# A change to a kernel

A Trainium2 kernel in raw Bass. Each change is traced through the code before it is run; then its result is given, and at the end why.

## The inputs

The reference program's inputs, by name, type and shape:

~~~text
x: float32 [3125, 160]
src: int32 [100000]
dst: int32 [100000]
edge_attr_3: float32 [100000, 3]
edge_attr_4: float32 [100000, 4]
edge_attr_64: float32 [100000, 64]
edge_attr_8: float32 [100000, 8]
node_vec1: float32 [3125, 1]
L0_gnn_Wsc0: float32 [64, 64]
L0_gnn_Wsc1: float32 [32, 32]
L0_gnn_Wl1_0: float32 [64, 64]
L0_gnn_Wl1_1: float32 [32, 32]
L0_gnn_Wfc1: float32 [8, 64]
L0_gnn_Wfc2: float32 [64, 64]
L0_gnn_Wfc3: float32 [64, 192]
L0_gnn_Wl2_s: float32 [96, 64]
L0_gnn_Wl2_v: float32 [96, 32]
L0_gnn_Wa: float32 [96, 1]
L1_gnn_W_skip0: float32 [64, 96]
L1_gnn_W_skip1: float32 [32, 32]
L1_gnn_W_nl0: float32 [64, 64]
L1_gnn_W_nl1: float32 [32, 32]
L1_gnn_W_fc1: float32 [64, 64]
L1_gnn_W_fc2: float32 [64, 224]
L1_gnn_W_out_s: float32 [96, 96]
L1_gnn_W_out_v: float32 [128, 32]
~~~

## The kernel

This version passes the check below. Parts that the changes do not touch are left out, as marked.

~~~python
from contextlib import ExitStack
import concourse.bass as bass
from concourse import mybir
from concourse.alu_op_type import AluOpType as ALU
F32 = mybir.dt.float32
I32 = mybir.dt.int32
ACT = mybir.ActivationFunctionType
AX = mybir.AxisListType
N, E = 3125, 100000
FT = 5
P = 128
NT = -(-N // P)
NP = NT * P
NC = NT // FT
assert NT % FT == 0
S, V = 64, 32
D = S + 3 * V
G = 4
NGRP = -(-E // (P * G))
NGRP += NGRP % 2
TILES = NGRP * G
EP = TILES * P
GE = G * P
WIN = 24
W8 = 8
SWEEP = -(-(N + 1) // W8)
ACCW = max(NP, N + WIN, SWEEP * W8 + WIN)
FEAT = 320
NTAB = 4
ZROWS = -(-(N + P) // (NGRP // 2))
TROWS = NGRP // 2 * ZROWS
OW = 96 + 96
GW = S + 5 * V
# ... lines 34 to 40 stand in the diff
RP = 112
RT = TILES // RP
assert RP * RT == TILES
NPAIR = TILES // 2
AHEAD = 3 * FT + 1
RING5 = 4
EPS = 1e-5
def since(eng, sem, count):
    if not isinstance(count, int) or count > 0:
        eng.wait_ge(sem, count)
# ... lines 51 to 55 left out
    first = min(-(-first // unroll) * unroll, total)
# ... lines 57 to 65 left out
def idle_matmuls(pe, bank, square, count, times=4):
    for _ in range(count):
        pe.matmul(bank, square, square.unsqueeze(1).to_broadcast([P, times, P]), start=True, stop=True)
# ... lines 69 to 72 left out
def gnn_kernel(nc, t, out):
    top = ExitStack()
    with top:
        def sb(ctx, name, shape, dt=F32):
            return ctx.enter_context(nc.sbuf_tensor(name, shape, dt))
        def pb(ctx, name, shape, dt=F32):
            return ctx.enter_context(nc.psum_tensor(name, shape, dt))
        def sem(ctx, name):
            return ctx.enter_context(nc.semaphore(name))
        src_f = sb(top, "src_f", [P, TILES])
        rel_f = sb(top, "rel_f", [P, TILES])
        dst_f = sb(top, "dst_f", [P, TILES])
        src_i = sb(top, "src_i", [P, TILES], I32)
        pad_off = sb(top, "pad_off", [P, TILES])
        base_i = sb(top, "base_i", [P, NGRP], I32)
        tile_i = sb(top, "tile_i", [P, TILES], I32)
        slot_f = sb(top, "slot_f", [P, NGRP])
        slot_rel = sb(top, "slot_rel", [P, NGRP])
        lane_f = sb(top, "lane_f", [P, 1])
        pos4 = sb(top, "pos4", [P, 4, WIN])
# ... lines 93 to 95 left out
        f1 = sb(top, "f1", [P, NT, D])
        xres = sb(top, "xres", [P, NT, D])
        a_col = sb(top, "a_col", [P, NT])
        a2_col = sb(top, "a2_col", [P, NT])
        win_ok = sb(top, "win_ok", [P, 1], I32)
        mv = sb(top, "mv", [P, NT, 2])
        rstd = sb(top, "rstd", [P, NT])
        ntmp = sb(top, "ntmp", [P, 2, NT])
# ... lines 104 to 117 left out
        with ExitStack() as cs:
# ... lines 119 to 121 left out
            c1, c1p = ExitStack(), ExitStack()
            base_f = sb(c1, "base_f", [P, NGRP])
            dst_i = sb(c1, "dst_i", [P, TILES], I32)
            slot_i = sb(c1, "slot_i", [P, NGRP], I32)
            lane_i = sb(c1, "lane_i", [P, 1], I32)
            cidx_i = sb(c1, "cidx_i", [P, 1], I32)
            cidx_f = sb(c1, "cidx_f", [P, 1])
            quad = sb(c1, "quad", [P, 4])
            mask4 = sb(c1, "mask4", [P, 4])
            posw = sb(c1, "posw", [P, WIN])
            tile_f = pad_off
            ones = sb(c1, "ones", [P, P])
            ext = sb(c1, "ext", [P, 6])
            w_s = sb(c1, "w_s", [S, 2, S])
            w_v = sb(c1, "w_v", [96, 2, 96])
            w_s2 = sb(c1, "w_s2", [S, 2, S])
            w_v2 = sb(c1, "w_v2", [96, 2, 96])
            xt = sb(c1, "xt", [P, 2, NP])
            xt_s, xt_v = xt[0:S, 0, :], xt[0:96, 1, :]
# ... lines 141 to 156 stand in the diff
            zeroed, dv, rdv, win_set, src_set = (sem(cs, n) for n in ("zeroed", "dv", "rdv", "win_set", "src_set"))
            dsq_done, droot_done = sem(cs, "dsq_done"), sem(cs, "droot_done")
            c2 = ExitStack()
            w1 = sb(c2, "w1", [16, P])
            w2 = sb(c2, "w2", [P, P])
            w3 = sb(c2, "w3", [P, 192])
# ... lines 163 to 167 left out
            gat = sb(c2, "gat", [P, 4, G, D])
            pos = sb(c2, "pos", [P, WIN])
            ohot = sb(c2, "ohot", [P, G, W8])
            sel = sb(c2, "sel", [P, 2, G, W8, 4])
            place = sb(c2, "place", [P, 2, 4, WIN])
# ... lines 173 to 176 left out
            ps_h1w, ps_h2w = (pb(c2, n, [P, 512]) for n in ("ps_h1", "ps_h2"))
            ps_h1, ps_h2 = ps_h1w[:, 0:256], ps_h2w[:, 0:256]
            ps_w = [pb(c2, f"ps_w{i}", [P, G, 256]) for i in range(2)]
            ps_p = pb(c2, "ps_p", [P, 512])
            ps_gw = pb(c2, "ps_g", [P, 2, 256])
# ... lines 182 to 198 left out
            bst = sb(c3, "bst", [P, NT, 6])
# ... lines 200 to 205 left out
            alpha = sb(c3, "alpha", [P, NT])
# ... lines 207 to 211 left out
            ps_r = [pb(c3, f"ps_r{i}", [P, 512]) for i in range(3)]
            ps_x = [pb(c3, f"ps_x{i}", [P, 4, P]) for i in range(2)]
# ... lines 214 to 246 left out
            gacc = sb(c4, "gacc", [P, D])
            gtmp = sb(c4, "gtmp", [P, 4, V])
            gfeat = sb(c4, "gfeat", [P, 3, P])
            ps_x4 = pb(c4, "ps_x4", [P, G, 512])
            ps_w4 = pb(c4, "ps_w4", [P, 2, 512])
            ps_o = pb(c4, "ps_o", [P, 2, 256])
            ps_d = pb(c4, "ps_d", [P, 2, 256])
# ... lines 254 to 267 left out
            upd = sb(c4, "upd", [P, 2, FT, D])
            bst5 = sb(c4, "bst5", [P, NT, 6])
            shift = sb(c4, "shift", [P, NT])
            orow = f1
            ps_so = [ps_x4[:, 2 * i:2 * i + 2, 0:FT * 96].rearrange("p h (a f) -> p h a f", a=FT) for i in range(2)]
            tin_a, tin_b = ([sem(cs, f"tin_{n}{i}") for i in range(NC)] for n in "ab")
# ... lines 274 to 281 left out
            def _(sp):
                def load_hot(g, r):
                    since(sp, hot4_done, g - 1)
                    sp.dma_start(dst_bc[:, r, :], t["hot_dst"][bass.ds(g, 1), :, :].squeeze(0)).then_inc(hot_in[r], 16)
                    sp.dma_start(dir_bc[:, r, :], t["hot_dir"][bass.ds(g, 1), :, :].squeeze(0)).then_inc(hot_in[r], 16)
                def load_edges(g, r):
                    sp.dma_start(ea64[:, r, :], t["ea64"][bass.ds(g, 1), :, :].squeeze(0)).then_inc(ea_in[r], 16)
                def load_src(g, r):
                    since(sp, same_done, g - 1)
# ... lines 291 to 316 stand in the diff
                    sp.dma_start(w2[S * h:S * h + S, S * h:S * h + S], t["L0_gnn_Wfc2"]).then_inc(w_in, 16)
                    sp.dma_start(w3raw[S * h:S * h + S, :], t["L0_gnn_Wfc3"]).then_inc(w_in, 16)
                sp.dma_start(y[:, :, :], t["ea4"]).then_inc(y_in, 16)
                def load_ea8(u, r):
# ... lines 321 to 327 stand in the diff
                    sp.wait_ge(dirs_ready, 1)
                    for a in range(RT):
                        sp.dma_start(sh_rows[:, a, 1:4, :], dirs[:, a, :, :]).then_inc(sh_out, 16)
                def spread_dirs(j):
                    sp.dma_start(t["hot_dir"][bass.ds(j * 2, 2), :, :].rearrange("g (k n c) e -> (g k) n (c e)", k=G, c=4),
                                 t["sh_rows"][bass.ds(j * 2 * G, 2 * G), :, :].rearrange("k c e -> k (c e)").unsqueeze(1)
                                 .to_broadcast([2 * G, W8, 4 * P])).then_inc(hot_out, 16)
                def load(u, j, r):
# ... lines 336 to 341 left out
                    if r == 0:
# ... lines 343 to 345 left out
                        sp.dma_start(t["hot_dst"][two, :, :].rearrange("g (k n) e -> (g k) n e", k=G),
                                     t["dst_rows"][two, :, :].rearrange("g k e -> (g k) e").unsqueeze(1)
                                     .to_broadcast([2 * G, 32, P])).then_inc(hot_out, 16)
# ... lines 349 to 366 left out
                for c in range(3):
                    q = slice(V * c, V * c + V)
# ... lines 369 to 377 left out
                for c in range(3):
                    q = slice(V * c, V * c + V)
# ... lines 380 to 382 left out
                for h in range(2):
                    q = slice(S * h, S * h + S)
                    sp.dma_start(wf1[q, q], t["L1_gnn_W_fc1"]).then_inc(w_in4, 16)
                    for c, at, lo, n in WF2_PARTS:
                        sp.dma_start(wf2[q, c, at:at + n], t["L1_gnn_W_fc2"][:, lo:lo + n]).then_inc(w_in4, 16)
# ... lines 388 to 394 left out
                for u in range(NT):
                    m, at = divmod(u, FT)
                    if u == AHEAD:
                        sp.wait_ge(r_ready, NT)
# ... lines 399 to 407 left out
                sp.wait_ge(y_out[0], 16 * (-(-NC // 2)))
                sp.wait_ge(y_out[1], 16 * (NC // 2))
                for r in range(3):
                    sp.wait_ge(feat_out[r], 16 * len(range(r, NT, 3)))
# ... lines 412 to 452 left out
                sp.wait_ge(o_out, 16 * NC)
            @block.gpsimd
            def _(pool):
                pool.memset(w_v[:, :, :], 0.0).then_inc(w_zero, 1)
# ... lines 457 to 460 left out
                pool.iota(lane_i[:, :], pattern=[[0, 1]], base=0, channel_multiplier=1).then_inc(lane_ok, 1)
                pool.iota(quad[:, :], pattern=[[1, 4]], base=0, channel_multiplier=0,
                          allow_small_or_imprecise_dtypes=True).then_inc(lane_ok, 1)
                pool.iota(posw[:, :], pattern=[[1, WIN]], base=P, channel_multiplier=0,
                          allow_small_or_imprecise_dtypes=True).then_inc(lane_ok, 1)
                for k in range(2):
                    pool.iota(rank_i[:, k:k + 1], pattern=[[0, 1]], base=(191 + k) << 23,
                              channel_multiplier=-(1 << 23)).then_inc(lane_ok, 1)
                pool.iota(pos[:, :], pattern=[[1, WIN]], base=0, channel_multiplier=0,
                          allow_small_or_imprecise_dtypes=True).then_inc(lane_ok, 1)
# ... lines 471 to 478 left out
                pool.wait_ge(f_out, 16 * NC)
                def gather(u, j, r):
# ... lines 481 to 485 left out
                    for k in range(G):
                        at = r % 4 * G + k
# ... lines 488 to 502 left out
                for u in range(NT):
# ... lines 504 to 508 left out
                    pool.tensor_copy(fst[:, r, 0, 96:FW].rearrange("p (c u) -> p c u", c=3)[:, :, 0:V],
                                     row[:, S:D].rearrange("p (c u) -> p c u", c=3))
                    pool.tensor_copy(fst[:, r, 1:4, 0:V], row[:, S:D].rearrange("p (c u) -> p c u", c=3))
# ... lines 512 to 522 left out
                def scatter(u, j, r):
# ... lines 524 to 527 left out
                    for k in range(2):
                        pool.indirect_dma_start(
                            out=t["tabs"][into[k]],
                            out_offset=bass.IndirectOffsetOnAxis(ap=sidx[:, r, k:k + 1], axis=0),
                            in_=summed[:, r, k, 0:OW], in_offset=None, compute_op=ALU.add,
# ... lines 533 to 539 left out
                def root5(m):
                    chunk = slice(m * FT, (m + 1) * FT)
                    first, var, scale, tmp = ntmp[:, 0, chunk], ntmp[:, 1, chunk], rstd[:, chunk], shift[:, chunk]
                    pool.wait_ge(lv5, m + 1)
                    link6(pool.tensor_tensor(first, var, a2_col[:, chunk], ALU.pow))
                    link6(pool.tensor_tensor(tmp, first, first, ALU.mult))
                    link6(pool.tensor_tensor(tmp, tmp, var, ALU.mult))
                    link6(pool.tensor_scalar(tmp, tmp, -0.5, 1.5, ALU.mult, ALU.add))
                    link6(pool.tensor_tensor(scale, first, tmp, ALU.mult))
                    link6(pool.tensor_tensor(tmp, mv[:, chunk, 0], scale, ALU.mult))
                    pool.tensor_scalar(tmp, tmp, -1.0, None, ALU.mult).then_inc(shift_done, 1)
                pool.memset(a2_col[:, :], -0.5).then_inc(half_set, 1)
                pool.wait_ge(half_set, 1)
                for m in range(NC):
                    root5(m)
            @block.scalar
            def _(act):
# ... lines 557 to 579 stand in the diff
                act.wait_ge(w_in, 16 * 6)
                act.activation(w3[:, :], w3raw[:, :], ACT.Copy, scale=1.0 / 8.0).then_inc(w3_ok, 1)
                def collect(u, r):
                    act.wait_ge(part_ready, u + 1)
                    since(act, agg_done, u - 1)
                    act.activation(parts[:, r % 2, :], ps_p[:, 0:FEAT], ACT.Copy).then_inc(part_done, 1)
                def gelus(u, j, r):
                    act.wait_ge(h1_ready, u + 1)
                    since(act, h2_ready, u - 1)
                    act.activation(h1[:, r % 2, :], ps_h1[:, :], ACT.Gelu_apprx_tanh,
                                   scale=8.0 ** -0.5).then_inc(g1_done, 1)
# ... lines 591 to 595 left out
                    act.activation(h2[:, r % 2, :], ps_h2[:, :], ACT.Gelu_apprx_tanh,
                                   scale=1.0 / 8.0).then_inc(g2_done, 1)
                    if r % 4 == 0 and runs(u + 4, NGRP):
                        since(act, prod_done, u - 8)
                        act.activation(gidx[:, (r // 4 + 1) % 4, :], src_i[:, bass.ds(u * G + 4 * G, 4 * G)],
                                       ACT.Copy).then_inc(gidx_done, 1)
# ... lines 602 to 611 left out
                act.activation(r_s[0:S, 0, :], r_raw[0:S, 0, 0:65], ACT.Copy, scale=inv).then_inc(r_ok, 1)
                act.activation(r_s[96:P, 1, :], r_raw[96:P, 1, 0:65], ACT.Copy, scale=inv * 3.0 ** -0.5).then_inc(r_ok, 1)
                for c in range(3):
                    act.activation(r_v[S:P, 1 + c, V * c:V * c + V], r_raw[S:P, 3, 0:V], ACT.Copy, scale=inv).then_inc(r_ok, 1)
                act.activation(r_v[0:96, 0, :], r_raw[0:96, 2, :], ACT.Copy, scale=inv).then_inc(r_ok, 1)
# ... lines 617 to 619 left out
                def out_rows(u):
                    m, at = divmod(u, FT)
                    act.wait_ge(y_ready, u + 1)
                    if at == 0 and m >= 2:
                        act.wait_ge(y_out[m % 2], 16 * (m // 2))
                    act.activation(f1[:, u, 0:D], ps_y[u % 2][:, 0:D], ACT.Copy)
                    act.activation(skrow[:, m % 2, at, :], ps_y[u % 2][:, D:D + OW], ACT.Copy).then_inc(y_done, 1)
                def root(m):
                    tiles = slice(m * FT, (m + 1) * FT)
# ... lines 629 to 631 left out
                for c, square in enumerate((nrm[:, 0, :], nrm[:, 1, :], rel_f[:, :])):
                    act.activation(square, sh[:, :, c], ACT.Square).then_inc(square_done, 1)
                root(0)
                for m in range(NC):
                    for u in range(m * FT, (m + 1) * FT):
# ... lines 637 to 639 left out
                        act.activation(xt2_v[:, u % 2, :], ps_x[u % 2][0:96, 1, :], ACT.Copy).then_inc(xt2_done, 1)
# ... lines 641 to 650 left out
                act.activation(ro_s[0:V, :], ro_raw[0:V, 0, :], ACT.Copy, scale=inv * 3.0 ** -0.5).then_inc(ro_ok, 1)
                act.activation(ro_s[V:S, :], ro_raw[V:S, 0, :], ACT.Copy, scale=inv).then_inc(ro_ok, 1)
                act.activation(ro_s[S:P, :], ro_raw[S:P, 0, :], ACT.Copy, scale=inv).then_inc(ro_ok, 1)
                for k in range(2):
                    for q in range(4):
                        cross = q == 3 or (k == 1 and q == 1)
                        act.activation(ro_v[V * q:V * q + V, k, :], ro_raw[V * q:V * q + V, 1 + k, :], ACT.Copy,
                                       scale=inv * (2.0 ** -0.5 if cross else 1.0)).then_inc(ro_ok, 1)
# ... lines 659 to 668 left out
                def step(s, j, r):
# ... lines 670 to 674 left out
                    if runs(u, NPAIR):
                        act.wait_ge(o_ready, u + 1)
                        since(act, d_ready, u - 1)
                        act.activation(msg[:, ur % 2, :, 0:96], ps_o[:, :, 0:96], ACT.Copy).then_inc(os_done, 1)
                    u, uj, ur = lagged(s, j, r, 2, 4)
                    if runs(u, NPAIR):
# ... lines 681 to 683 left out
                        act.activation(summed[:, ur, :, :], ps_d[:, :, 0:LW], ACT.Copy).then_inc(sum_done, 1)
# ... lines 685 to 690 left out
                def normalise(m):
                    act.wait_ge(shift_done, m + 1)
                    for u in range(m * FT, (m + 1) * FT):
                        act.activation(orow[:, u, :], orow[:, u, :], ACT.Identity, scale=rstd[:, u:u + 1],
                                       bias=shift[:, u:u + 1]).then_inc(on_done, 1)
                act.activation(shift[:, 0:1], rstd[:, 0:1], ACT.Sigmoid)
                for m in range(NC + 1):
                    if m < NC:
# ... lines 699 to 706 left out
            def window_sums(pe, part, at, r, ready):
                v0, v1 = 2 * S, 2 * S + 96
                for c in range(3):
                    pe.matmul(ps_g[r][V * c:V * c + V, 72:96], part[:, v0 + V * c:v0 + V * c + V], at[:, 0, :],
                              start=True, stop=True)
                for c in range(3):
                    pe.matmul(ps_g[r][96:P, 72:96], part[:, v1 + V * c:v1 + V * c + V], at[:, 1 + c, :],
                              start=c == 0, stop=c == 2)
                for h in range(2):
                    last = pe.matmul(ps_g[r][S * h:S * h + S, 0:72], part[:, S * h:S * h + S],
                                     at[:, h:h + 3, :].rearrange("p c w -> p (c w)"), start=True, stop=True)
                last.then_inc(ready, 1)
            @block.tensor
            def _(pe):
                pe.wait_ge(consts, 1)
                idle_matmuls(pe, ps_warm[:, :], ones[:, :], 5)
# ... lines 723 to 739 stand in the diff
                pe.wait_ge(f_ready, NT)
                pe.wait_ge(res_ready, NT)
                pe.wait_ge(w_in, 16 * 6)
                pe.wait_ge(w3_ok, 1)
                def layer1(u, r, j):
                    pe.wait_ge(ea8_in[r], 16 * (j + 1))
# ... lines 746 to 800 left out
                def nodes():
                    def update(u):
                        since(pe, xp_done, u - 2)
                        here = slice(u * P, u * P + P)
# ... lines 805 to 811 left out
                    def turn(u):
# ... lines 813 to 815 left out
                        pe.transpose(ps_x[u % 2][0:96, 1, :], xres[:, u, S:D], ident[:, :]).then_inc(tr_done, 1)
# ... lines 817 to 844 left out
                def second_layer(gather):
# ... lines 846 to 854 left out
                    def step(s, j, r):
# ... lines 856 to 858 left out
                        if runs(s, NPAIR):
                            pe.wait_ge(relu_done, j * 2 + r // 2 + 1)
                            since(pe, feat_done, s)
                            at = slice(P * (r % 2), P * (r % 2) + P)
# ... lines 863 to 899 left out
                def sweep_gather(g, r, turn):
                    for k in range(G):
# ... lines 902 to 904 left out
                        with pe.Fori(0, NT) as b:
                            settled(pe, goh_done, q * NT + b + 1, passed_g)
                            pe.transpose(ps_x4[:, 2, 3 * P:4 * P], goh[:, :], ident[:, :]).then_inc(gt_ready, 1)
                            settled(pe, goht_done, q * NT + b + 1, passed_g)
                            pe.matmul(ps_x4[:, 3, 0:D], goht[:, :], f1[:, bass.ds(b, 1), 0:D].squeeze(1),
# ... lines 910 to 938 left out
                for m in range(NC):
# ... lines 940 to 942 left out
                    for n, part in enumerate((tsum[:, m % 2, :, :], tabs[:, m % RING5, 2, :, :], tabs[:, m % RING5, 3, :, :])):
# ... lines 944 to 947 left out
                                             start=n == 0, stop=n == 2)
                    last.then_inc(so_ready, 1)
            @block.vector
            def _(dve):
                done = [0]
                def first(ins):
# ... lines 954 to 998 stand in the diff
                dve.wait_ge(zeroed, 2)
                dve.wait_ge(y_in, 16)
                rowed = [0]
                def linkr(ins):
                    rowed[0] += 1
                    ins.then_inc(rdv, 1)
# ... lines 1005 to 1010 left out
                def row_sums():
                    linkr(dve.tensor_tensor(dsq, dsq, dtmp, ALU.add))
                    linkr(dve.tensor_tensor(dtmp, dirs[:, :, 2, :], dirs[:, :, 2, :], ALU.mult))
                def row_last():
                    dve.tensor_tensor(dsq, dsq, dtmp, ALU.add).then_inc(dsq_done, 1)
# ... lines 1016 to 1021 left out
                def row_factor():
                    linkr(dve.tensor_scalar(dtmp, dtmp, -0.5 * 3.0 ** 0.5, 1.5 * 3.0 ** 0.5, ALU.mult, ALU.add))
                    linkr(dve.tensor_tensor(dinv, dinv, dtmp, ALU.mult))
                def row_dirs():
                    dve.tensor_tensor(dirs, dirs, dinv.unsqueeze(2).to_broadcast([RP, RT, 3, P]),
                                      ALU.mult).then_inc(dirs_ready, 1)
                def select(u, r, rel, count):
                    since(dve, sel_ready, count - 1)
                    dve.tensor_tensor(ohot[:, :, :], pos[:, 0:W8].unsqueeze(1).to_broadcast([P, G, W8]),
                                      rel.unsqueeze(2).to_broadcast([P, G, W8]), ALU.is_equal).then_inc(hot_done, 1)
                    dve.wait_ge(hot_done, count)
                    dve.tensor_tensor(sel[:, r, :, :, :], ohot[:, :, :].unsqueeze(3).to_broadcast([P, G, W8, 4]),
                                      y[:, bass.ds(u * G, G), :].unsqueeze(2).to_broadcast([P, G, W8, 4]),
                                      ALU.mult).then_inc(sel_ready, 1)
                def positions(r, slot):
                    dve.tensor_scalar(place[:, r, :, :], pos4[:, :, :], slot, None, ALU.is_equal).then_inc(place_ready, 1)
                def products(u, j, r):
# ... lines 1039 to 1041 left out
                    dve.tensor_tensor(feats[:, h, :, 0:2 * S].rearrange("p k (a s) -> p k a s", a=2),
                                      ps_w[h][:, :, 0:2 * S].rearrange("p k (a s) -> p k a s", a=2),
                                      gat[:, r, :, 0:S].unsqueeze(2).to_broadcast([P, G, 2, S]), ALU.mult)
                    gv = gat[:, r, :, S:D].rearrange("p k (c u) -> p k c u", c=3)
                    for to, at in ((2 * S, 2 * S), (2 * S + 96, 2 * S + V)):
                        last = dve.tensor_tensor(feats[:, h, :, to:to + 96].rearrange("p k (c u) -> p k c u", c=3),
                                                 ps_w[h][:, :, at:at + V].unsqueeze(2).to_broadcast([P, G, 3, V]),
                                                 gv, ALU.mult)
                    last.then_inc(prod_done, 1)
                def add_window(r, base):
                    for acc, at, n in ((acc_a, 0, 3), (acc_b, 72, 1)):
                        part = acc[:, :, bass.ds(base, WIN)]
# ... lines 1054 to 1085 left out
                def general():
                    positions(0, lane_f[:, 0:1])
                    def step(u, j, r):
# ... lines 1089 to 1100 left out
                        dve.tensor_copy(dcur[:, :], dst_f[:, bass.ds(u * G, G)]).then_inc(cur_done, 1)
                        with dve.Fori(0, SWEEP) as n:
# ... lines 1103 to 1108 left out
                            dve.tensor_scalar(dcur[:, :], dcur[:, :], float(-W8), None, ALU.add).then_inc(cur_done, 1)
                    steps(dve, NGRP, step, 12, 4)
                def nodes():
# ... lines 1112 to 1119 left out
                    def updated(u):
                        here, ps = xres[:, u, :], ps_r[u % 3]
                        dve.wait_ge(r_ready, u + 1)
                        dve.tensor_tensor(alpha[:, u:u + 1], ps[:, S:S + 1], a2_col[:, u:u + 1], ALU.mult).then_inc(al_done, 1)
# ... lines 1124 to 1126 left out
                        dve.scalar_tensor_tensor(here[:, S:D], ps[:, 65:161], alpha[:, u:u + 1], here[:, S:D],
                                                 ALU.mult, ALU.add).then_inc(xp_done, 1)
                        dve.wait_ge(xp_done, u + 1)
                        dve.bn_stats(bst[:, u, :], here).then_inc(bs_done, 1)
                    def squares():
                        dve.wait_ge(square_done, 3)
                        link(dve.tensor_tensor(nrm[:, 0, :], nrm[:, 0, :], nrm[:, 1, :], ALU.add))
                        dve.tensor_tensor(nrm[:, 0, :], nrm[:, 0, :], rel_f[:, :], ALU.add).then_inc(sq_done, 1)
# ... lines 1135 to 1146 left out
                    for m in range(NC):
# ... lines 1148 to 1155 left out
                        dve.tensor_scalar(ntmp[:, 1, tiles], mv[:, tiles, 1], EPS, None, ALU.add).then_inc(ln_var, 1)
# ... lines 1157 to 1159 left out
                        for u in chunk:
                            dve.tensor_scalar(xres[:, u, :], xres[:, u, :], mv[:, u, 0:1], rstd[:, u:u + 1],
                                              ALU.subtract, ALU.mult).then_inc(x1_done, 1)
                    parts[NC - 2]()
                def second_layer(sweep):
                    def window_hot(g, r, turn):
                        dve.wait_ge(hot_in[r], 32 * (turn + 1))
                        since(dve, x_ready, g - 1)
                        dve.scalar_tensor_tensor(hot[:, r, :], dst_bc[:, r, :], slot_f[:, bass.ds(g, 1)], dir_bc[:, r, :],
                                                 ALU.is_equal, ALU.mult).then_inc(hot4_done, 1)
                    def equal(g, r, turn):
                        dve.wait_ge(sb_in[r], 16 * (turn + 1))
                        since(dve, d_ready, 2 * (g - 1))
                        dve.tensor_tensor(same[:, r, :, :], src_bc[:, r, :, :],
                                          src_f[:, bass.ds(g * G, G)].unsqueeze(2).to_broadcast([P, G, P]),
                                          ALU.is_equal).then_inc(same_done, 1)
# ... lines 1176 to 1182 left out
                    def finish(u, r):
# ... lines 1184 to 1188 left out
                        dve.tensor_tensor(msg[:, r % 2, :, 96:OW], ps_o[:, :, 128:224],
                                          ash[:, :, :, :].rearrange("p k c u -> p k (c u)"), ALU.add).then_inc(ov_done, 1)
                    def target(u, r):
# ... lines 1192 to 1196 left out
                        dve.tensor_tensor(sidx[:, r, :], moved[:, r % 2, :], src_f[:, two], ALU.add).then_inc(sidx_done, 1)
# ... lines 1198 to 1226 left out
                def sweep(g):
                    for k in range(G):
# ... lines 1229 to 1232 left out
                        dve.tensor_copy(gcur[:, :], dst_f[:, bass.ds(q, 1)]).then_inc(gcur_done, 1)
                        with dve.Fori(0, NT) as b:
                            settled(dve, gcur_done, q * (NT + 1) + b + 1, passed_g)
                            dve.tensor_scalar(goh[:, :], lane[:, :], gcur[:, 0:1], None, ALU.is_equal).then_inc(goh_done, 1)
# ... lines 1237 to 1240 left out
                            dve.tensor_scalar(gcur[:, :], gcur[:, :], float(-P), None, ALU.add).then_inc(gcur_done, 1)
# ... lines 1242 to 1256 left out
                        dve.scalar_tensor_tensor(gacc[:, 0:V], v[1], y[1], gtmp[:, 3, :], ALU.mult, ALU.add).then_inc(gstep, 1)
                        settled(dve, gstep, q * 2 + 2, passed)
                        dve.scalar_tensor_tensor(gfeat[:, 0, 0:V], v[2], y[2], gacc[:, 0:V],
                                                 ALU.mult, ALU.add).then_inc(gfeat_done, 1)
# ... lines 1261 to 1276 left out
                def pair(m):
                    dve.wait_ge(tin_a[m], 32)
                    since(dve, so_ready, m - 1)
                    dve.tensor_tensor(tsum[:, m % 2, :, :], tabs[:, m % RING5, 0, :, :], tabs[:, m % RING5, 1, :, :],
                                      ALU.add).then_inc(pair_done, 1)
                def update5(m):
# ... lines 1283 to 1286 left out
                    dve.tensor_tensor(upd[:, r, :, S:D].rearrange("p a (c u) -> p a c u", c=3),
                                      so[:, 1, :, :].rearrange("p a (c u) -> p a c u", c=3),
                                      sg[:, r, :, S:96].unsqueeze(2).to_broadcast([P, FT, 3, V]), ALU.mult).then_inc(upd_done, 1)
                    dve.wait_ge(upd_done, m + 1)
                    dve.tensor_tensor(orow[:, chunk, 0:S], xres[:, chunk, 0:S], upd[:, r, :, 0:S], ALU.add)
                    dve.tensor_tensor(orow[:, chunk, S:D].rearrange("p a (u c) -> p a c u", c=3),
                                      xres[:, chunk, S:D].rearrange("p a (c u) -> p a c u", c=3),
                                      upd[:, r, :, S:D].rearrange("p a (c u) -> p a c u", c=3), ALU.add).then_inc(res_done, 1)
# ... lines 1295 to 1301 left out
                    dve.tensor_scalar(ntmp[:, 1, chunk], mv[:, chunk, 1], EPS, None, ALU.add).then_inc(lv5, 1)
# ... lines 1303 to 1309 left out
def layer_norm_scale(dve, link, ntmp, rstd, root_ready, tiles, turn):
    root, var, scale = ntmp[:, 0, tiles], ntmp[:, 1, tiles], rstd[:, tiles]
# ... lines 1312 to 1318 left out
    first = -(-max(lag + 2, head) // unroll) * unroll
# ... lines 1320 to 1375 left out
~~~

## The check

Each version is built for the chip and then run in the instruction-level simulator with its race detector on. The run must end, and the outputs must be finite and agree with the reference within bounds. A version can fail by a data race, a semaphore race, a deadlock, NaN or inf, wrong values, a read of memory that it has not written, or a refusal by the build. The simulator fills memory that was never written with NaN and refuses most reads of bytes that still belong to an earlier tile.

## Change 1, to the kernel above

~~~diff
--- before.py
+++ after.py
@@ -34,7 +34,7 @@
 FW = 288
 LW = OW + 1
 ROWS_IN, ROWS_FROM, ROWS_ROOT, ROWS_OUT, CATCH_UP = 2, 4, 9, 14, 16
-RESIDUAL_AT = 15
+LOADS_AT = 15
 CHUNK = (0, 32, 160)
 WF2_PARTS = ((0, 0, 160, 32), (0, 32, 0, 64), (1, 0, 64, 96), (1, 96, 192, 32),
              (2, 0, 128, 32), (2, 32, 192, 32), (2, 64, 128, 32), (2, 96, 192, 32))
@@ -141,16 +141,14 @@
             dirs = xt[0:RP, 0, 0:RT * 3 * P].rearrange("p (a c e) -> p a c e", a=RT, c=3)
             dsq, dinv, dtmp = (xt[0:RP, 1, k * RT * P:(k + 1) * RT * P].rearrange("p (a e) -> p a e", a=RT) for k in range(3))
             frow = sb(c1, "frow", [P, NC, FT, D])
-            ps_n = [pb(c1p, f"ps_n{i}", [P, 512]) for i in range(4)]
-            ps_c = [pb(c1p, f"ps_c{i}", [P, 512]) for i in range(2)]
+            ps_n = [pb(c1p, f"ps_n{i}", [P, 512]) for i in range(6)]
             ps_e = pb(c1p, "ps_e", [P, 512])
             ps_warm = pb(c1p, "ps_warm", [P, 512])
             c1p.close()
             idx_in, tile_in, src_in, lane_ok = (sem(cs, n) for n in ("idx_in", "tile_in", "src_in", "lane_ok"))
             dirs_in, dirs_ready, sh_out = (sem(cs, n) for n in ("dirs_in", "dirs_ready", "sh_out"))
-            wl_in, ws_in, wn_scaled = (sem(cs, n) for n in ("wl_in", "ws_in", "wn_scaled"))
-            x_in, a_in = sem(cs, "x_in"), sem(cs, "a_in")
-            xt_in = [sem(cs, f"xt_in{i}") for i in range(NC)]
+            wn_in, wn_scaled, a_in = (sem(cs, n) for n in ("wn_in", "wn_scaled", "a_in"))
+            x_in = [sem(cs, f"x_in{i}") for i in range(NC)]
             f_out = sem(cs, "f_out")
             consts, ext_done, cnt_ps = (sem(cs, n) for n in ("consts", "ext_done", "cnt_ps"))
             n_ready, f_ready, res_ready = (sem(cs, n) for n in ("n_ready", "f_ready", "res_ready"))
@@ -291,26 +289,24 @@
                     sp.dma_start(src_bc[:, r, :, :].rearrange("p k e -> p (k e)"),
                                  t["src_rows"][bass.ds(g, 1), :].to_broadcast([P, GE])).then_inc(sb_in[r], 16)
                 sp.wait_ge(w_zero, 1)
-                sp.dma_start(w_s[:, 0, :], t["L0_gnn_Wl1_0"]).then_inc(wl_in, 16)
+                sp.dma_start(w_s[:, 0, :], t["L0_gnn_Wl1_0"]).then_inc(wn_in, 16)
+                sp.dma_start(w_s[:, 1, :], t["L0_gnn_Wsc0"]).then_inc(wn_in, 16)
                 for c in range(3):
-                    sp.dma_start(w_v[V * c:V * c + V, 0, V * c:V * c + V], t["L0_gnn_Wl1_1"]).then_inc(wl_in, 16)
+                    for k, name in enumerate(("L0_gnn_Wl1_1", "L0_gnn_Wsc1")):
+                        sp.dma_start(w_v[V * c:V * c + V, k, V * c:V * c + V], t[name]).then_inc(wn_in, 16)
                 for m in range(NC):
                     here = slice(m * FT * P, (m + 1) * FT * P)
-                    sp.dma_start(xt_s[:, here], t["xt"][0:S, here]).then_inc(xt_in[m], 16)
+                    sp.dma_start(xt_s[:, here], t["xt"][0:S, here]).then_inc(x_in[m], 16)
                 sp.dma_start(dst_i[:, :], t["dst_col"]).then_inc(idx_in, 16)
                 sp.dma_start(base_i[:, :], t["dst_first"][0:1, :].to_broadcast([P, NGRP])).then_inc(idx_in, 16)
                 sp.dma_start(tile_i[:, :], t["tile_first"][0:1, :].to_broadcast([P, TILES])).then_inc(tile_in, 16)
                 for k in range(G):
                     sp.dma_start(slot_i[32 * k:32 * k + 32, :],
                                  t["slot_first"][k:k + 1, :].to_broadcast([32, NGRP])).then_inc(tile_in, 16)
-                sp.dma_start(w_s[:, 1, :], t["L0_gnn_Wsc0"]).then_inc(ws_in, 16)
-                for c in range(3):
-                    sp.dma_start(w_v[V * c:V * c + V, 1, V * c:V * c + V], t["L0_gnn_Wsc1"]).then_inc(ws_in, 16)
                 sp.dma_start(src_i[:, :], t["src_col"]).then_inc(src_in, 16)
-                sp.wait_ge(n_ready, RESIDUAL_AT)
+                sp.wait_ge(n_ready, LOADS_AT)
                 ea3_rows = t["ea3_rows"].rearrange("(a p) c e -> p a c e", p=RP)
                 sh_rows = t["sh_rows"].rearrange("(a p) c e -> p a c e", p=RP)
-                sp.dma_start(xres[:, :, :], t["x_rows"]).then_inc(x_in, 16)
                 sp.wait_ge(w_zero, 3)
                 for h in range(2):
                     sp.dma_start(w1[8 * h:8 * h + 8, S * h:S * h + S], t["L0_gnn_Wfc1"]).then_inc(w_in, 16)
@@ -321,7 +317,7 @@
                     since(sp, h1_ready, u - 1)
                     sp.dma_start(ea8[:, r, :], t["ea8"][:, bass.ds(u * 256, 256)]).then_inc(ea8_in[r], 16)
                 def load_rows():
-                    sp.wait_ge(n_ready, 2 * NT)
+                    sp.wait_ge(n_ready, NT)
                     for a in range(RT):
                         sp.dma_start(dirs[:, a, :, :], ea3_rows[:, a, :, :]).then_inc(dirs_in, 16)
                 def store_rows():
@@ -557,23 +553,21 @@
                 act.dma_start(a_col[:, :], t["a_col"]).then_inc(a_in, 16)
                 for m in range(NC):
                     here = slice(m * FT * P, (m + 1) * FT * P)
-                    act.dma_start(xt_v[:, here], t["xt"][S:D, here]).then_inc(xt_in[m], 16)
-                act.wait_ge(wl_in, 16 * 4)
-                act.activation(w_s2[:, 0, :], w_s[:, 0, :], ACT.Copy, scale=1.0 / 8.0).then_inc(wn_scaled, 1)
-                act.activation(w_v2[:, 0, :], w_v[:, 0, :], ACT.Copy, scale=float(V) ** -0.5).then_inc(wn_scaled, 1)
+                    act.dma_start(xt_v[:, here], t["xt"][S:D, here]).then_inc(x_in[m], 16)
+                    act.dma_start(xres[:, m * FT:(m + 1) * FT, :], t["x_rows"][:, m * FT:(m + 1) * FT, :]).then_inc(x_in[m], 16)
+                act.wait_ge(wn_in, 16 * 8)
+                act.activation(w_s2[:, :, :], w_s[:, :, :], ACT.Copy, scale=1.0 / 8.0).then_inc(wn_scaled, 1)
+                act.activation(w_v2[:, :, :], w_v[:, :, :], ACT.Copy, scale=float(V) ** -0.5).then_inc(wn_scaled, 1)
                 act.wait_ge(a_in, 16)
                 for u in range(NT):
                     m, at = divmod(u, FT)
                     act.wait_ge(n_ready, u + 1)
-                    act.activation(frow[:, m, at, :], ps_n[u % 4][:, 0:D], ACT.Copy,
+                    act.activation(frow[:, m, at, :], ps_n[u % 6][:, 0:D], ACT.Copy,
                                    scale=a_col[:, u:u + 1]).then_inc(f_ready, 1)
                     if at == FT - 1:
                         act.wait_ge(f_ready, u + 1)
                         act.dma_start(tile_rows(t["f0"], m),
                                       frow[:, m, :, :]).then_inc(f_out, 16)
-                act.wait_ge(ws_in, 16 * 4)
-                act.activation(w_s2[:, 1, :], w_s[:, 1, :], ACT.Copy, scale=1.0 / 8.0).then_inc(wn_scaled, 1)
-                act.activation(w_v2[:, 1, :], w_v[:, 1, :], ACT.Copy, scale=float(V) ** -0.5).then_inc(wn_scaled, 1)
                 act.wait_ge(src_in, 16)
                 act.activation(gidx[:, 0, :], src_i[:, 0:4 * G], ACT.Copy).then_inc(gidx_done, 1)
                 act.activation(src_f[:, :], src_i[:, :], ACT.Copy).then_inc(src_set, 1)
@@ -723,17 +717,13 @@
                 pe.wait_ge(wn_scaled, 2)
                 for u in range(NT):
                     if u % FT == 0:
-                        pe.wait_ge(xt_in[u // FT], 32)
-                    since(pe, f_ready, u - 3)
+                        pe.wait_ge(x_in[u // FT], 48)
+                    since(pe, f_ready, u - 5)
+                    since(pe, res_ready, u - 5)
+                    parts_n = ps_n[u % 6][:, 0:2 * D].rearrange("p (k f) -> p k f", k=2)
                     here = slice(u * P, u * P + P)
-                    pe.matmul(ps_n[u % 4][:, 0:S], xt_s[:, here], w_s2[:, 0, :], start=True, stop=True)
-                    pe.matmul(ps_n[u % 4][:, S:D], xt_v[:, here], w_v2[:, 0, :], start=True, stop=True).then_inc(n_ready, 1)
-                pe.wait_ge(wn_scaled, 4)
-                for u in range(NT):
-                    since(pe, res_ready, u - 1)
-                    here = slice(u * P, u * P + P)
-                    pe.matmul(ps_c[u % 2][:, 0:S], xt_s[:, here], w_s2[:, 1, :], start=True, stop=True)
-                    pe.matmul(ps_c[u % 2][:, S:D], xt_v[:, here], w_v2[:, 1, :], start=True, stop=True).then_inc(n_ready, 1)
+                    pe.matmul(parts_n[:, :, 0:S], xt_s[:, here], w_s2[:, :, :], start=True, stop=True)
+                    pe.matmul(parts_n[:, :, S:D], xt_v[:, here], w_v2[:, :, :], start=True, stop=True).then_inc(n_ready, 1)
                 pe.wait_ge(ext_done, 1)
                 pe.wait_ge(consts, 3)
                 pe.matmul(ps_e[:, 0:1], ones[:, :], ext[:, 2:3], start=True, stop=True).then_inc(cnt_ps, 1)
@@ -954,45 +944,64 @@
                     done[0] += 1
                     ins.then_inc(dv, 1)
                     dve.wait_ge(dv, done[0])
-                dve.wait_ge(lane_ok, 6)
-                first(dve.tensor_scalar(cidx_i[:, :], lane_i[:, :], 3, None, ALU.bitwise_and))
-                first(dve.tensor_copy(cidx_f[:, :], cidx_i[:, :]))
-                first(dve.tensor_scalar(mask4[:, :], quad[:, :], cidx_f[:, 0:1], None, ALU.is_equal))
-                first(dve.tensor_tensor(pos4[:, :, :], posw[:, :].unsqueeze(1).to_broadcast([P, 4, WIN]),
-                                        mask4[:, :].unsqueeze(2).to_broadcast([P, 4, WIN]), ALU.mult))
-                first(dve.tensor_scalar(pos4[:, :, :], pos4[:, :, :], -float(P), None, ALU.add))
-                first(dve.tensor_scalar(lane_i[:, :], lane_i[:, :], 2, W8 - 1, ALU.logical_shift_right, ALU.bitwise_and))
-                first(dve.tensor_copy(lane_f[:, :], lane_i[:, :]))
-                dve.wait_ge(idx_in, 32)
-                first(dve.tensor_copy(dst_f[:, :], dst_i[:, :]))
-                first(dve.tensor_copy(base_f[:, :], base_i[:, :]))
-                first(dve.tensor_tensor(rel_f[:, :].rearrange("p (g k) -> p g k", k=G),
-                                        dst_f[:, :].rearrange("p (g k) -> p g k", k=G),
-                                        base_f[:, :].unsqueeze(2).to_broadcast([P, NGRP, G]), ALU.subtract))
-                first(dve.tensor_reduce(ext[:, 0:1], rel_f[:, :], AX.X, ALU.max))
-                first(dve.tensor_reduce(ext[:, 1:2], rel_f[:, :], AX.X, ALU.min))
-                first(dve.tensor_scalar(ext[:, 0:1], ext[:, 0:1], float(WIN), None, ALU.is_ge))
-                first(dve.tensor_scalar(ext[:, 1:2], ext[:, 1:2], 0.0, None, ALU.is_lt))
-                first(dve.tensor_tensor(ext[:, 2:3], ext[:, 0:1], ext[:, 1:2], ALU.add))
-                dve.wait_ge(tile_in, 16 * (1 + G))
-                first(dve.tensor_copy(tile_f[:, :], tile_i[:, :]))
-                first(dve.tensor_tensor(tile_f[:, :], dst_f[:, :], tile_f[:, :], ALU.subtract))
-                first(dve.tensor_reduce(ext[:, 3:4], tile_f[:, :], AX.X, ALU.max))
-                first(dve.tensor_reduce(ext[:, 4:5], tile_f[:, :], AX.X, ALU.min))
-                first(dve.tensor_scalar(ext[:, 3:4], ext[:, 3:4], float(W8), None, ALU.is_ge))
-                first(dve.tensor_scalar(ext[:, 4:5], ext[:, 4:5], 0.0, None, ALU.is_lt))
-                first(dve.tensor_tensor(ext[:, 3:4], ext[:, 3:4], ext[:, 4:5], ALU.add))
-                dve.tensor_tensor(ext[:, 2:3], ext[:, 2:3], ext[:, 3:4], ALU.add).then_inc(ext_done, 1)
-                first(dve.tensor_copy(slot_f[:, :], slot_i[:, :]))
-                first(dve.tensor_scalar(slot_f[:, :], slot_f[:, :], lane_f[:, 0:1], None, ALU.add))
-                first(dve.tensor_tensor(slot_rel[:, :], slot_f[:, :], base_f[:, :], ALU.subtract))
+                def lanes():
+                    dve.wait_ge(lane_ok, 6)
+                    first(dve.tensor_scalar(cidx_i[:, :], lane_i[:, :], 3, None, ALU.bitwise_and))
+                    first(dve.tensor_copy(cidx_f[:, :], cidx_i[:, :]))
+                    first(dve.tensor_scalar(mask4[:, :], quad[:, :], cidx_f[:, 0:1], None, ALU.is_equal))
+                    first(dve.tensor_tensor(pos4[:, :, :], posw[:, :].unsqueeze(1).to_broadcast([P, 4, WIN]),
+                                            mask4[:, :].unsqueeze(2).to_broadcast([P, 4, WIN]), ALU.mult))
+                    first(dve.tensor_scalar(pos4[:, :, :], pos4[:, :, :], -float(P), None, ALU.add))
+                    first(dve.tensor_scalar(lane_i[:, :], lane_i[:, :], 2, W8 - 1, ALU.logical_shift_right, ALU.bitwise_and))
+                    first(dve.tensor_copy(lane_f[:, :], lane_i[:, :]))
+                def group_rel():
+                    dve.wait_ge(idx_in, 32)
+                    first(dve.tensor_copy(dst_f[:, :], dst_i[:, :]))
+                    first(dve.tensor_copy(base_f[:, :], base_i[:, :]))
+                    first(dve.tensor_tensor(rel_f[:, :].rearrange("p (g k) -> p g k", k=G),
+                                            dst_f[:, :].rearrange("p (g k) -> p g k", k=G),
+                                            base_f[:, :].unsqueeze(2).to_broadcast([P, NGRP, G]), ALU.subtract))
+                def group_ext():
+                    first(dve.tensor_reduce(ext[:, 0:1], rel_f[:, :], AX.X, ALU.max))
+                    first(dve.tensor_reduce(ext[:, 1:2], rel_f[:, :], AX.X, ALU.min))
+                def tile_rel():
+                    dve.wait_ge(tile_in, 16 * (1 + G))
+                    first(dve.tensor_copy(tile_f[:, :], tile_i[:, :]))
+                    first(dve.tensor_tensor(tile_f[:, :], dst_f[:, :], tile_f[:, :], ALU.subtract))
+                def tile_ext():
+                    first(dve.tensor_reduce(ext[:, 3:4], tile_f[:, :], AX.X, ALU.max))
+                    first(dve.tensor_reduce(ext[:, 4:5], tile_f[:, :], AX.X, ALU.min))
+                def judge():
+                    first(dve.tensor_scalar(ext[:, 0:1], ext[:, 0:1], float(WIN), None, ALU.is_ge))
+                    first(dve.tensor_scalar(ext[:, 1:2], ext[:, 1:2], 0.0, None, ALU.is_lt))
+                    first(dve.tensor_tensor(ext[:, 2:3], ext[:, 0:1], ext[:, 1:2], ALU.add))
+                    first(dve.tensor_scalar(ext[:, 3:4], ext[:, 3:4], float(W8), None, ALU.is_ge))
+                    first(dve.tensor_scalar(ext[:, 4:5], ext[:, 4:5], 0.0, None, ALU.is_lt))
+                    first(dve.tensor_tensor(ext[:, 3:4], ext[:, 3:4], ext[:, 4:5], ALU.add))
+                    dve.tensor_tensor(ext[:, 2:3], ext[:, 2:3], ext[:, 3:4], ALU.add).then_inc(ext_done, 1)
+                def slots():
+                    first(dve.tensor_copy(slot_f[:, :], slot_i[:, :]))
+                    first(dve.tensor_scalar(slot_f[:, :], slot_f[:, :], lane_f[:, 0:1], None, ALU.add))
+                    first(dve.tensor_tensor(slot_rel[:, :], slot_f[:, :], base_f[:, :], ALU.subtract))
+                    first(dve.tensor_tensor(a2_col[:, :], a_col[:, :], a_col[:, :], ALU.mult))
                 dve.wait_ge(a_in, 16)
-                first(dve.tensor_tensor(a2_col[:, :], a_col[:, :], a_col[:, :], ALU.mult))
-                dve.wait_ge(x_in, 16)
                 for u in range(NT):
-                    dve.wait_ge(n_ready, NT + u + 1)
-                    dve.scalar_tensor_tensor(xres[:, u, :], ps_c[u % 2][:, 0:D], a_col[:, u:u + 1], xres[:, u, :],
+                    dve.wait_ge(f_ready, u + 1)
+                    dve.scalar_tensor_tensor(xres[:, u, :], ps_n[u % 6][:, D:2 * D], a_col[:, u:u + 1], xres[:, u, :],
                                              ALU.mult, ALU.add).then_inc(res_ready, 1)
+                    if u == 4:
+                        lanes()
+                    if u == 9:
+                        group_rel()
+                    if u == 12:
+                        group_ext()
+                    if u == 15:
+                        tile_rel()
+                    if u == 18:
+                        tile_ext()
+                    if u == 21:
+                        judge()
+                slots()
                 dve.wait_ge(cnt_ps, 1)
                 dve.tensor_scalar(win_ok[:, :], ps_e[:, 0:1], 0.0, None, ALU.is_equal).then_inc(win_set, 1)
                 dve.wait_ge(win_set, 1)
~~~

### Trace

Constants: N = 3125, so NT = 25, NP = 3200, NC = 5, FT = 5, D = 64 + 96 = 160, TILES = 784, RT = 7.

1. The hunks in order.
- `RESIDUAL_AT` is renamed `LOADS_AT`, still 15.
- `ps_n` grows from 4 to 6 banks and `ps_c` goes. `wl_in` and `ws_in` merge into `wn_in`. `xt_in[m]` and `x_in` merge into `x_in[m]`.
- SP issues all 8 weight DMAs on `wn_in`, the `xt_s` loads on `x_in[m]`, and no longer loads `xres`.
- `load_rows` waits `n_ready >= NT` instead of `2 * NT`.
- ACT loads the `xres` chunks on `x_in[m]`, waits `wn_in >= 128`, scales both halves of `w_s2` and `w_v2` at once, and reads `ps_n[u % 6]`.
- PE runs one loop: waits `x_in[m] >= 48`, `f_ready` and `res_ready` at `u - 5`, two matmuls into `parts_n`.
- DVE's index chain is cut into functions, all but `slots()` placed inside the residual loop, which waits on `f_ready` and reads `ps_n[u % 6][:, D:2 * D]`. `a2_col` moves into `slots()`.

2. PSUM space. Before: 4 + 2 + `ps_e` + `ps_warm` = 8 banks. After: 6 + 1 + 1 = 8 banks. The count fits.

3. Matmul shapes. `parts_n` is `[128, 2, 160]` over columns 0:320 of one bank. The first matmul has stationary `xt_s[:, here]` of `[64, 128]` and moving `w_s2[:, :, :]` of `[64, 2, 64]`, so 128 columns, written to 0:64 and 160:224. The second has `[96, 128]` against `[96, 2, 96]`, so 192 columns, written to 64:160 and 224:320. Partitions come from dim 0 and the later step of 160 elements stays inside the 512-element row. Both outputs lie in one bank. Columns 0:160 hold the k = 0 product that ACT reads, and 160:320 hold the k = 1 product that DVE reads; the four ranges cover 0:320 with no hole.

4. Does the second `start=True` spoil the first result? The Trainium skill, PSUM — Partial Sum Buffer, states that a first matmul clears the written bits of the bank, not the data. Each matmul is a whole group with `start=True, stop=True`, so nothing accumulates afterwards and both results stay.

5. Do ACT and DVE meet in one bank? Both now read `ps_n[u % 6]`, and the same page warns that two readers of a bank collide even on disjoint columns. `dve.wait_ge(f_ready, u + 1)` holds the DVE read until the ACT activation that carries `.then_inc(f_ready, 1)` for tile u has completed. While DVE reads bank u % 6, ACT may be at u + 1 to u + 5, all other banks. ACT at u + 6 needs `n_ready >= u + 7`, which PE gives only after `res_ready >= u + 1`.

6. Bank reuse by PE. For u = 0 to 5 `since` gets a count of at most 0 and emits nothing; banks 0 to 5 are fresh in this loop. At u = 6, bank 0: waits `f_ready >= 1` and `res_ready >= 1`, the two readers of tile 0. At u = 13, bank 1: waits for 8, tile 7. At u = 24, bank 0: waits for 19, tile 18. Each semaphore has a single incrementing engine, one per tile.

7. DMA counts. `wn_in`: 2 + 3 × 2 = 8 DMAs, 128, and the wait is `16 * 8`, the full total. `x_in[m]`: `xt_s` from SP, `xt_v` and `xres` from ACT, 48, and PE waits for 48. The Trainium skill, DMA: Bandwidth & Descriptors, warns of partial counts on a shared semaphore; both waits here are totals, so no subset meets them.

8. Who orders the `xres` load before DVE's read, now that `dve.wait_ge(x_in, 16)` is gone? The chain is `x_in[u // 5] >= 48` on PE, matmul u, `n_ready`, ACT activation u, `f_ready >= u + 1`. For u = 0 it is chunk 0; for u = 24 it is chunk 4, waited at u = 20. The five slices `m * 5:(m + 1) * 5` cover tiles 0 to 24. No printed line touches `xres` earlier.

9. `w_v` zeroing. `pool.memset(w_v[:, :, :], 0.0)` covers both halves, and `sp.wait_ge(w_zero, 1)` precedes all six block DMAs. ACT's whole-tensor copy follows `wn_in >= 128`, so every byte it reads is written. `w_s` is filled by its two DMAs. `wn_scaled` now ends at 2, which PE's kept wait matches; the wait for 4 is removed with its increments.

10. `n_ready` now ends at 25. `load_rows` overwrites `xt` through `dirs`, and waits for 25, the last matmul that reads `xt_v`. The Trainium skill, TensorE: Matmul & The Clock Gate, states that matmuls complete in program order, so the `xt_s` reads are done too. `LOADS_AT` = 15 is reachable. DVE's old `NT + u + 1` wait is removed. Whether an omitted line waits on `n_ready` above 25 cannot be seen.

11. Deadlock through the interleaved DVE waits? `group_rel` (u = 9) needs `idx_in >= 32` and `tile_rel` (u = 15) needs `tile_in >= 80`. SP issues those DMAs before `sp.wait_ge(n_ready, LOADS_AT)`, behind only `w_zero >= 1`. `lanes` needs `lane_ok >= 6`, from Pool iotas ahead of `pool.wait_ge(f_out, ...)`; Pool lines 457 to 460 are left out. `judge` at u = 21 raises `ext_done`, which PE waits on only after its loop. No printed cycle forms.

12. DVE read-after-write order. Each step of `lanes`, `group_rel`, `group_ext`, `tile_rel`, `tile_ext` and `judge` goes through `first`, which waits for its own completion. `judge` reads ext 0, 1 (u = 12) and 3, 4 (u = 18), all written earlier, and the arithmetic is the old one with the first compares moved later. `dst_f` (u = 9) precedes its use in `tile_rel` (u = 15). `slots` reads `slot_i`, covered by the `tile_in` wait at u = 15, `lane_f` from u = 4, `base_f` from u = 9, and `a_col` after `a_in >= 16`. The residual instructions touch only `xres[:, u, :]`, disjoint from these.

13. Do moved writes lose an order that `res_ready` once implied? `slot_f`, `slot_rel` and `a2_col` are now written after the last `res_ready` increment. Their printed readers at this stage, `window_hot` and `updated`, run on DVE after the `first` waits; Pool's `a2_col` memset comes at the kernel's end, with its preceding lines omitted. `win_set` is still raised after `slots()`. The removed second ACT scaling took only the `ws_in` wait with it. PE keeps `f_ready >= NT` and `res_ready >= NT` before the banks pass to the next phase.

14. No fault was found in the printed lines. The riskiest new access is DVE's read of `ps_n[u % 6][:, D:2 * D]` in the bank ACT also reads, closed by `dve.wait_ge(f_ready, u + 1)` and, for reuse, by `since(pe, res_ready, u - 5)`. The residual risk lies in the strided matmul output and in omitted lines. The forecast is a pass.

Verdict before the run: it passes the check (chance of passing: 85 in 100).

### Result

The version passed the check. It also gave the right result on a Trainium2 chip.

## Why change 1 passed

A near version failed with a data race:

~~~text
PsumBankConflict: PSUM bank conflict (core 0): Activation READ(ps_n0) and the earlier DVE READ(ps_n0) both use PSUM bank 0, partitions 0-31, and nothing orders them: the earlier instruction is DVE instruction #1 and engine Activation is only synchronized with DVE instructions through #0.
[cut]
~~~

From that version to this one:

~~~diff
--- before.py
+++ after.py
@@ -142,5 +142,5 @@
             dsq, dinv, dtmp = (xt[0:RP, 1, k * RT * P:(k + 1) * RT * P].rearrange("p (a e) -> p a e", a=RT) for k in range(3))
             frow = sb(c1, "frow", [P, NC, FT, D])
-            ps_n = [pb(c1p, f"ps_n{i}", [P, 512]) for i in range(4)]
+            ps_n = [pb(c1p, f"ps_n{i}", [P, 512]) for i in range(6)]
             ps_e = pb(c1p, "ps_e", [P, 512])
             ps_warm = pb(c1p, "ps_warm", [P, 512])
@@ -563,5 +563,5 @@
                     m, at = divmod(u, FT)
                     act.wait_ge(n_ready, u + 1)
-                    act.activation(frow[:, m, at, :], ps_n[u % 4][:, 0:D], ACT.Copy,
+                    act.activation(frow[:, m, at, :], ps_n[u % 6][:, 0:D], ACT.Copy,
                                    scale=a_col[:, u:u + 1]).then_inc(f_ready, 1)
                     if at == FT - 1:
@@ -719,7 +719,7 @@
                     if u % FT == 0:
                         pe.wait_ge(x_in[u // FT], 48)
-                    since(pe, f_ready, u - 3)
-                    since(pe, res_ready, u - 3)
-                    parts_n = ps_n[u % 4][:, 0:2 * D].rearrange("p (k f) -> p k f", k=2)
+                    since(pe, f_ready, u - 5)
+                    since(pe, res_ready, u - 5)
+                    parts_n = ps_n[u % 6][:, 0:2 * D].rearrange("p (k f) -> p k f", k=2)
                     here = slice(u * P, u * P + P)
                     pe.matmul(parts_n[:, :, 0:S], xt_s[:, here], w_s2[:, :, :], start=True, stop=True)
@@ -987,6 +987,6 @@
                 dve.wait_ge(a_in, 16)
                 for u in range(NT):
-                    dve.wait_ge(n_ready, u + 1)
-                    dve.scalar_tensor_tensor(xres[:, u, :], ps_n[u % 4][:, D:2 * D], a_col[:, u:u + 1], xres[:, u, :],
+                    dve.wait_ge(f_ready, u + 1)
+                    dve.scalar_tensor_tensor(xres[:, u, :], ps_n[u % 6][:, D:2 * D], a_col[:, u:u + 1], xres[:, u, :],
                                              ALU.mult, ALU.add).then_inc(res_ready, 1)
                     if u == 4:
~~~

Merging the two matmul loops puts both products of a tile in one PSUM bank: ACT reads `ps_n[u % 6][:, 0:D]` and DVE reads `ps_n[u % 6][:, D:2 * D]`. The Trainium skill, PSUM — Partial Sum Buffer, gives the deciding rule: two engines may not touch the same bank and quadrant at once, reads against reads and disjoint columns included. Before the change, DVE read separate banks, `ps_c`.

The line that keeps it right is `dve.wait_ge(f_ready, u + 1)`: `f_ready` rises when ACT's activation of tile u completes, so DVE reads afterwards. ACT returns to that bank at tile u + 6, behind `n_ready`, which PE raises only after `since(pe, res_ready, u - 5)`.

The near version had `dve.wait_ge(n_ready, u + 1)`, the same wait ACT uses, so one matmul released both readers. The message names that pair: Activation READ(ps_n0) and the earlier DVE READ(ps_n0), bank 0, partitions 0-31, with Activation synchronized with DVE only through #0 while the read is DVE instruction #1. This is likely tile 0. Message and skill page agree. The bank count does not order the pair; four banks with the `f_ready` wait is not run.

The trace in hindsight. Step 5 decided it: it named the shared bank and closed it with `dve.wait_ge(f_ready, u + 1)`, the wait the near version lacked. Step 12 is false in two details, neither of which changes the forecast. The last instruction of `judge` does not go through `first`: it raises `ext_done`, and PE reads `ext[:, 2:3]` behind `pe.wait_ge(ext_done, 1)`. The residual instructions also read `ps_n` and `a_col`, which the interleaved functions do not write. The pass settles the doubts about the strided matmul output (step 14) and about an omitted wait on `n_ready` above 25 (step 10). Steps 8, 10, 11 and 13 rested partly on left-out lines: earlier uses of `xres`, other `n_ready` waits, the Pool preamble, and the readers of `slot_f`, `slot_rel` and `a2_col`.

To carry over. When a change merges two matmul results into one PSUM bank that ScalarE and VectorE both read, check that one reader waits on the other's completion semaphore, since a shared wait on the matmul releases both and disjoint columns do not separate them. Check also that the matmul reusing the bank waits for both readers.
